# A change to a kernel

A Trainium2 kernel in raw Bass. Each change is traced through the code before it is run; then its result is given, and at the end why.

## The inputs

From the reference program:

~~~python
kernel_name = 'mk_dlrm_tower_d1_rec_r8_8f5d8a'
~~~

The reference program's inputs, by name, type and shape:

~~~text
dense_ctx: float32 [512, 16]
ids: int32 [512, 40]
tbl_0: float32 [1000, 64]
tbl_1: float32 [1250, 64]
tbl_2: float32 [1250, 64]
tbl_3: float32 [1250, 64]
tbl_4: float32 [125000, 64]
tbl_5: float32 [1000, 64]
tbl_6: float32 [125000, 64]
tbl_7: float32 [125000, 64]
tbl_8: float32 [1000, 64]
tbl_9: float32 [1250, 64]
tbl_10: float32 [1000, 64]
tbl_11: float32 [1000, 64]
tbl_12: float32 [1000, 64]
tbl_13: float32 [1250, 64]
tbl_14: float32 [1250, 64]
tbl_15: float32 [12500, 64]
tbl_16: float32 [1250, 64]
tbl_17: float32 [12500, 64]
tbl_18: float32 [12500, 64]
tbl_19: float32 [1000, 64]
tbl_20: float32 [1000, 64]
tbl_21: float32 [12500, 64]
tbl_22: float32 [1250, 64]
tbl_23: float32 [1000, 64]
tbl_24: float32 [1250, 64]
tbl_25: float32 [1000, 64]
tbl_26: float32 [12500, 64]
tbl_27: float32 [1000, 64]
tbl_28: float32 [1250, 64]
tbl_29: float32 [12500, 64]
tbl_30: float32 [12500, 64]
tbl_31: float32 [1250, 64]
tbl_32: float32 [1250, 64]
tbl_33: float32 [1000, 64]
tbl_34: float32 [1000, 64]
tbl_35: float32 [1000, 64]
tbl_36: float32 [1250, 64]
tbl_37: float32 [1250, 64]
tbl_38: float32 [1000, 64]
tbl_39: float32 [1250, 64]
W_top1: float32 [796, 512]
b_top1: float32 [512]
W_top2: float32 [512, 256]
b_top2: float32 [256]
W_top3: float32 [256, 1]
L0_rec_param: float32 [64, 780, 64]
~~~

## The kernel

This version passes the check below.

~~~python
from contextlib import ExitStack
import concourse.bass as bass
from concourse import mybir
P = 128
BATCH = 512
TABLES = 40
EMB = 64
DENSE = 16
HID1 = 512
HID2 = 256
BLOCKS = TABLES // 2
ROWBLKS = BATCH // P
QUAD = 32
F32 = mybir.dt.float32
F32R = mybir.dt.float32r
I32 = mybir.dt.int32
ALU = mybir.AluOpType
ACT = mybir.ActivationFunctionType
def plan_steps():
    steps, ends = [], []
    for m in range(BLOCKS):
        steps += [("cross", m, j) for j in range(m)] if m > 1 else [("cross", 0, 1)] * m
        if m % 2:
            steps.append(("diag", m - 1, m))
        ends.append(len(steps))
    return steps, ends
def tile_pairs():
    tiles = []
    for kind, m, j in plan_steps()[0]:
        if kind == "cross":
            tiles += [((2 * j, c), (2 * j + 1, c)) for c in (2 * m, 2 * m + 1)]
        else:
            tiles += [((2 * k, 2 * k + 1), None) for k in (m, j)]
    return tiles
def table_order(rows_of):
    first = [c for c, n in enumerate(rows_of) if n == LOOKUP_ROWS][:2 * LOOKED_UP_BLOCKS]
    assert len(first) == 2 * LOOKED_UP_BLOCKS
    return first + [c for c in range(len(rows_of)) if c not in first]
STEPS, BLOCK_END = plan_steps()
NSTEPS = len(STEPS)
CHUNK = 4
CHUNKS = NSTEPS // CHUNK
BATCH_STEPS = 4
ZTILES = 2 * P // QUAD * QUAD // 4
ZSTEPS = ZTILES // 2
ZCHUNKS = -(-NSTEPS // ZSTEPS)
DENSE_ROW = 8
def z_row(tile, odd):
    chunk, at = divmod(tile, ZTILES)
    return chunk * P + (at % 4) * QUAD + 2 * (at // 4) + odd
RAW_SLOTS = 3
W_SLOTS = 3
X_SLOTS = 3
V_SLOTS = 3
PROD_SLOTS = 8
LOOKED_UP_BLOCKS = 2
LOOKUP_ROWS = 1000
LOOKUP_CHUNKS = 8
LOOKUP_PARTS = LOOKUP_ROWS // LOOKUP_CHUNKS
HOT_SLOTS = 4
BLOCK_LEAD = 10
ROW_SLOTS = 4
def block_prep_at():
    at = {0: [0, 1]}
    for m in range(1, BLOCKS - 1):
        at.setdefault(max(BLOCK_END[m - 1], BLOCK_END[m] - BLOCK_LEAD), []).append(m + 1)
    return at
def chunk_prep_at():
    at = {0: [0, 1]}
    for k in range(2, CHUNKS):
        at.setdefault(CHUNK * (k - 2) + 1, []).append(k)
    return at
def dlrm_tower(nc, dense_t, ids, first_ids, tables, weights, w1, b1, w2, b2, w3, ident_in, row_no_in, out):
    assert NSTEPS % CHUNK == 0 and NSTEPS % BATCH_STEPS == 0
    prep_block, prep_chunk = block_prep_at(), chunk_prep_at()
    K1 = ZCHUNKS
    K2 = HID1 // P
    K3 = HID2 // P
    mlp_parts = [(1, k) for k in range(K1)] + [(2, k) for k in range(K2)]
    split_mlp_at = {2 * NSTEPS // 3 + 5 * i: part for i, part in enumerate(mlp_parts)}
    with ExitStack() as ctx:
        def sb(name, shape, dt):
            return ctx.enter_context(nc.sbuf_tensor(name, shape, dt))
        def sem(name):
            return ctx.enter_context(nc.semaphore(name))
        ident = sb("ident", [P, P + 2 * QUAD], F32)
        selector = sb("selector", [P, 2 * QUAD], F32)
        ids_sb = sb("ids_sb", [P, ROWBLKS, TABLES], I32)
        rows = sb("rows", [P, ROW_SLOTS, ROWBLKS, 2, EMB], F32)
        x_t = sb("x_t", [P, BLOCKS, BATCH], F32)
        x_split = sb("x_split", [P, 2, 2, BATCH], F32R)
        x_dup = sb("x_dup", [P, X_SLOTS, 2, 2, BATCH], F32R)
        raw = sb("raw", [P, RAW_SLOTS, CHUNK * P], F32)
        w_high = sb("w_high", [P, 2, CHUNK * P], F32R)
        w_low = sb("w_low", [P, 2, CHUNK * P], F32R)
        w_st = sb("w_st", [P, W_SLOTS, 2, CHUNK * P], F32R)
        prod = sb("prod", [P, PROD_SLOTS, 2, BATCH], F32)
        z_high = sb("z_high", [P, K1, BATCH], F32R)
        z_low = sb("z_low", [P, K1, BATCH], F32R)
        w3_sb = sb("w3_sb", [P, K3], F32)
        b1_sb = sb("b1_sb", [P, K2], F32)
        b2_sb = sb("b2_sb", [P, K3], F32)
        dense_sb = sb("dense_sb", [DENSE, BATCH], F32)
        row_no = sb("row_no", [P, LOOKUP_CHUNKS], F32)
        w1_raw = sb("w1_raw", [P, HID1], F32)
        w1_high = sb("w1_high", [P, K1, HID1], F32R)
        w1_low = sb("w1_low", [P, K1, HID1], F32R)
        w2_raw = w1_raw[:, 0:HID2]
        w2_high = sb("w2_high", [P, K2, HID2], F32R)
        w2_low = sb("w2_low", [P, K2, HID2], F32R)
        look_ids = prod[:, 0:LOOKED_UP_BLOCKS, :, :].bitcast(I32)
        look_rows = prod[:, LOOKED_UP_BLOCKS:2 * LOOKED_UP_BLOCKS, :, :]
        one_hot = prod[:, 2 * LOOKED_UP_BLOCKS:, :, :].rearrange("p a b n -> p (a b) n")
        assert 2 * LOOKED_UP_BLOCKS + HOT_SLOTS // 2 <= PROD_SLOTS and LOOKUP_CHUNKS * EMB == BATCH
        h1 = prod[:, 0:2, :, :].rearrange("p a b n -> p (a b) n")
        h1_high = x_dup[:, 0, :, :, :].rearrange("p a b n -> p (a b) n")
        h1_low = x_dup[:, 1, :, :, :].rearrange("p a b n -> p (a b) n")
        h2 = prod[:, 4, :, :]
        y_sb = prod[0:1, 5, 0, :]
        v_ps = ctx.enter_context(nc.psum_tensor("v_ps", [P, V_SLOTS, 2, BATCH], F32))
        z_ps = ctx.enter_context(nc.psum_tensor("z_ps", [P, BATCH], F32))
        t_ps = ctx.enter_context(nc.psum_tensor("t_ps", [P, BATCH], F32))
        h1_ps = v_ps[:, 0:2, :, :].rearrange("p a b n -> p (a b) n")
        h2_ps = v_ps[:, 2, :, :]
        y_ps = t_ps[0:1, :]
        look_ps = v_ps[:, V_SLOTS - 1, :, :]
        consts_loaded = sem("consts_loaded")
        ids_loaded = sem("ids_loaded")
        row_no_loaded = sem("row_no_loaded")
        mlp_loaded = sem("mlp_loaded")
        w1_loaded = sem("w1_loaded")
        w2_loaded = sem("w2_loaded")
        look_loaded = [sem(f"look_loaded{m}") for m in range(LOOKED_UP_BLOCKS)]
        one_hot_done = sem("one_hot_done")
        one_hot_used = sem("one_hot_used")
        gathered = [sem(f"gathered{m}") for m in range(BLOCKS)]
        transposed = sem("transposed")
        x_copied = sem("x_copied")
        x_low_done = sem("x_low_done")
        x_dup_moved = [sem(f"x_dup_moved{i}") for i in range(X_SLOTS)]
        raw_loaded = [sem(f"raw_loaded{i}") for i in range(RAW_SLOTS)]
        w_high_done = sem("w_high_done")
        w_st_high = sem("w_st_high")
        w_low_done = sem("w_low_done")
        w_low_moved = [sem(f"w_low_moved{i}") for i in range(W_SLOTS)]
        v_done = sem("v_done")
        prod_done = sem("prod_done")
        reduced = sem("reduced")
        z_high_done = sem("z_high_done")
        z_low_done = sem("z_low_done")
        w1_high_done = sem("w1_high_done")
        w1_low_done = sem("w1_low_done")
        w2_high_done = sem("w2_high_done")
        w2_low_done = sem("w2_low_done")
        h1_summed = sem("h1_summed")
        h1_done = sem("h1_done")
        h1_high_done = sem("h1_high_done")
        h1_low_done = sem("h1_low_done")
        h2_summed = sem("h2_summed")
        h2_done = sem("h2_done")
        y_summed = sem("y_summed")
        y_done = sem("y_done")
        y_stored = sem("y_stored")
        block = ctx.enter_context(nc.Block())
        def selector_at(tile):
            first = QUAD - 1 - 2 * (tile % ZTILES // 4)
            return selector[:, first:first + QUAD]
        @block.sync
        def _(sp):
            def load_raw(k):
                if k >= RAW_SLOTS:
                    sp.wait_ge(w_high_done, k - RAW_SLOTS + 1)
                    sp.wait_ge(w_st_high, 2 * (k - RAW_SLOTS + 1))
                    sp.wait_ge(w_low_done, k - RAW_SLOTS + 1)
                sp.dma_start(raw[:, k % RAW_SLOTS, :], weights[:, k * CHUNK * P:(k + 1) * CHUNK * P]) \
                    .then_inc(raw_loaded[k % RAW_SLOTS], 16)
            def move_low(k):
                sp.wait_ge(w_low_done, k + 1)
                if k >= W_SLOTS:
                    sp.wait_ge(v_done, CHUNK * (k - W_SLOTS + 1))
                sp.dma_start(w_st[EMB:P, k % W_SLOTS, 0, :].bitcast(F32), w_low[0:EMB, k % 2, :].bitcast(F32)) \
                    .then_inc(w_low_moved[k % W_SLOTS], 16)
                sp.dma_start(w_st[0:EMB, k % W_SLOTS, 1, :].bitcast(F32), w_low[EMB:P, k % 2, :].bitcast(F32)) \
                    .then_inc(w_low_moved[k % W_SLOTS], 16)
            def duplicate(m):
                sp.wait_ge(x_copied, 2 * (m + 1))
                sp.wait_ge(x_low_done, m + 1)
                if m >= X_SLOTS:
                    sp.wait_ge(v_done, BLOCK_END[(m - X_SLOTS) | 1])
                for half in range(2):
                    for table in range(2):
                        sp.dma_start(x_dup[half * EMB:(half + 1) * EMB, m % X_SLOTS, table, :, :].bitcast(F32),
                                     x_split[table * EMB:(table + 1) * EMB, m % 2, :, :].bitcast(F32)) \
                            .then_inc(x_dup_moved[m % X_SLOTS], 16)
            sp.dma_start(row_no[:, :], row_no_in).then_inc(row_no_loaded, 16)
            for m in range(LOOKED_UP_BLOCKS):
                sp.dma_start(look_ids[:, m, :, :].rearrange("p a n -> p (a n)"),
                             first_ids[m:m + 1, :].to_broadcast([P, 2 * BATCH])).then_inc(look_loaded[m], 16)
                for table in range(2):
                    sp.dma_start(look_rows[0:LOOKUP_PARTS, m, table, :],
                                 tables[2 * m + table].rearrange("(p k) e -> p (k e)", k=LOOKUP_CHUNKS)) \
                        .then_inc(look_loaded[m], 16)
                if m == 0:
                    load_raw(0)
            for k in range(1, RAW_SLOTS):
                load_raw(k)
            sp.dma_start(ident[:, :], ident_in[:, 0:P + 2 * QUAD]).then_inc(consts_loaded, 16)
            sp.dma_start(selector[:, :], ident_in[:, P + 2 * QUAD:]).then_inc(consts_loaded, 16)
            sp.dma_start(dense_sb[:, :], dense_t).then_inc(consts_loaded, 16)
            for t in range(NSTEPS):
                for k in prep_chunk.get(t, []):
                    if RAW_SLOTS <= k + RAW_SLOTS - 1 < CHUNKS:
                        load_raw(k + RAW_SLOTS - 1)
                    move_low(k)
                for m in prep_block.get(t, []):
                    duplicate(m)
                layer, k = split_mlp_at.get(t + 4, (0, 0))
                if layer:
                    src, dst, loaded, low_done = ((w1, w1_raw, w1_loaded, w1_low_done) if layer == 1 else
                                                  (w2, w2_raw, w2_loaded, w2_low_done))
                    if k >= 1:
                        sp.wait_ge(low_done, k)
                    elif layer == 2:
                        sp.wait_ge(w1_low_done, K1)
                    sp.dma_start(dst[:, :], src[k * P:(k + 1) * P, :]).then_inc(loaded, 16)
                if t == CHUNK:
                    sp.dma_start(b1_sb[:, :], b1).then_inc(mlp_loaded, 16)
                    sp.dma_start(b2_sb[:, :], b2).then_inc(mlp_loaded, 16)
                    sp.dma_start(w3_sb[:, :], w3).then_inc(mlp_loaded, 16)
            sp.wait_ge(y_done, 1)
            sp.dma_start(out, y_sb).then_inc(y_stored, 16)
            sp.wait_ge(y_stored, 16)
        @block.gpsimd
        def _(pool):
            def split_mlp_weights(part):
                layer, k = part
                sb_raw, high, low, high_done, low_done = (
                    (w1_raw, w1_high, w1_low, w1_high_done, w1_low_done) if layer == 1 else
                    (w2_raw, w2_high, w2_low, w2_high_done, w2_low_done))
                pool.wait_ge(high_done, k + 1)
                pool.tensor_tensor(low[:, k, :], sb_raw[:, :], high[:, k, :], ALU.subtract) \
                    .then_inc(low_done, 1)
            pool.dma_start(ids_sb[:, :, :], ids.rearrange("(k p) c -> p k c", p=P)).then_inc(ids_loaded, 16)
            pool.wait_ge(ids_loaded, 16)
            for m in range(LOOKED_UP_BLOCKS, BLOCKS):
                if m - ROW_SLOTS >= LOOKED_UP_BLOCKS:
                    pool.wait_ge(transposed, m - ROW_SLOTS + 1)
                for table in range(2):
                    for k in range(ROWBLKS):
                        c = 2 * m + table
                        pool.indirect_dma_start(
                            rows[:, m % ROW_SLOTS, k, table, :], None, tables[c],
                            bass.IndirectOffsetOnAxis(ap=ids_sb[:, k, c:c + 1], axis=0),
                        ).then_inc(gathered[m], 16)
            for part in mlp_parts:
                split_mlp_weights(part)
        @block.scalar
        def _(act):
            def split_chunk(k):
                act.wait_ge(raw_loaded[k % RAW_SLOTS], 16 * (k // RAW_SLOTS + 1))
                if k >= 2:
                    act.wait_ge(w_low_done, k - 1)
                nc.scalar.activation(w_high[:, k % 2, :], raw[:, k % RAW_SLOTS, :], ACT.Copy) \
                    .then_inc(w_high_done, 1)
                if k >= W_SLOTS:
                    act.wait_ge(v_done, CHUNK * (k - W_SLOTS + 1))
                for tile in range(2):
                    half = slice(tile * EMB, (tile + 1) * EMB)
                    nc.scalar.activation(w_st[half, k % W_SLOTS, tile, :], raw[half, k % RAW_SLOTS, :],
                                         ACT.Copy).then_inc(w_st_high, 1)
            def copy_block(m):
                src = look_ps[:, m, :] if m < LOOKED_UP_BLOCKS else t_ps[:, :]
                act.wait_ge(transposed, m + 1)
                nc.scalar.activation(x_t[:, m, :], src, ACT.Copy).then_inc(x_copied, 1)
                if m >= 2:
                    act.wait_ge(x_dup_moved[(m - 2) % X_SLOTS], 64 * ((m - 2) // X_SLOTS + 1))
                    act.wait_ge(x_low_done, m - 1)
                nc.scalar.activation(x_split[:, m % 2, 0, :], src, ACT.Copy).then_inc(x_copied, 1)
            def z_chunk(n):
                act.wait_ge(reduced, min((n + 1) * ZSTEPS, NSTEPS) // BATCH_STEPS)
                nc.scalar.activation(z_high[:, n, :], z_ps[:, :], ACT.Copy).then_inc(z_high_done, 1)
            for t in range(NSTEPS):
                for k in prep_chunk.get(t, []):
                    split_chunk(k)
                for m in prep_block.get(t, []):
                    copy_block(m)
                if t >= ZSTEPS + 4 and (t - 4) % ZSTEPS == 0:
                    z_chunk((t - 4) // ZSTEPS - 1)
                layer, k = split_mlp_at.get(t, (0, 0))
                if layer == 1:
                    act.wait_ge(w1_loaded, 16 * (k + 1))
                    nc.scalar.activation(w1_high[:, k, :], w1_raw[:, :], ACT.Copy).then_inc(w1_high_done, 1)
                if layer == 2:
                    act.wait_ge(w2_loaded, 16 * (k + 1))
                    nc.scalar.activation(w2_high[:, k, :], w2_raw[:, :], ACT.Copy).then_inc(w2_high_done, 1)
            z_chunk(ZCHUNKS - 1)
            act.wait_ge(mlp_loaded, 48)
            for i in range(K2):
                act.wait_ge(h1_summed, i + 1)
                nc.scalar.activation(h1[:, i, :], h1_ps[:, i, :], ACT.Relu, bias=b1_sb[:, i:i + 1]) \
                    .then_inc(h1_done, 1)
                nc.scalar.activation(h1_high[:, i, :], h1_ps[:, i, :], ACT.Relu, bias=b1_sb[:, i:i + 1]) \
                    .then_inc(h1_high_done, 1)
            for i in range(K3):
                act.wait_ge(h2_summed, i + 1)
                nc.scalar.activation(h2[:, i, :], h2_ps[:, i, :], ACT.Relu, bias=b2_sb[:, i:i + 1]) \
                    .then_inc(h2_done, 1)
            act.wait_ge(y_summed, 1)
            nc.scalar.activation(y_sb, y_ps, ACT.Copy).then_inc(y_done, 1)
        @block.vector
        def _(dve):
            def low_chunk(k):
                dve.wait_ge(w_high_done, k + 1)
                if k >= 2:
                    dve.wait_ge(w_low_moved[(k - 2) % W_SLOTS], 32 * ((k - 2) // W_SLOTS + 1))
                nc.vector.tensor_tensor(w_low[:, k % 2, :], raw[:, k % RAW_SLOTS, :], w_high[:, k % 2, :],
                                        ALU.subtract).then_inc(w_low_done, 1)
            def low_block(m):
                dve.wait_ge(x_copied, 2 * (m + 1))
                if m >= 2:
                    dve.wait_ge(x_dup_moved[(m - 2) % X_SLOTS], 64 * ((m - 2) // X_SLOTS + 1))
                nc.vector.tensor_tensor(x_split[:, m % 2, 1, :], x_t[:, m, :], x_split[:, m % 2, 0, :],
                                        ALU.subtract).then_inc(x_low_done, 1)
            def z_chunk(n):
                dve.wait_ge(z_high_done, n + 1)
                nc.vector.tensor_tensor(z_low[:, n, :], z_ps[:, :], z_high[:, n, :], ALU.subtract) \
                    .then_inc(z_low_done, 1)
            def multiply(t):
                kind, m, j = STEPS[t]
                dve.wait_ge(v_done, t + 1)
                if t >= PROD_SLOTS:
                    dve.wait_ge(reduced, (t - PROD_SLOTS) // BATCH_STEPS + 1)
                if j > m:
                    dve.wait_ge(x_copied, 2 * j + 1)
                if kind == "cross":
                    x = x_t[:, j, :].unsqueeze(1).to_broadcast([P, 2, BATCH])
                else:
                    x = x_t[:, m:m + 2, :]
                nc.vector.tensor_tensor(prod[:, t % PROD_SLOTS, :, :], v_ps[:, t % V_SLOTS, :, :], x,
                                        ALU.mult).then_inc(prod_done, 1)
            def one_hots(m, chunks):
                dve.wait_ge(look_loaded[m], 48)
                for k in chunks:
                    for table in range(2):
                        n = 2 * (m * LOOKUP_CHUNKS + k) + table
                        at = n - 2 * m * LOOKUP_CHUNKS
                        if at >= HOT_SLOTS:
                            dve.wait_ge(one_hot_used, n - HOT_SLOTS + 1 - m)
                        elif m >= 1:
                            dve.wait_ge(transposed, m)
                        nc.vector.tensor_scalar(one_hot[:, n % HOT_SLOTS, :], look_ids[:, m, table, :],
                                                row_no[:, k:k + 1], None, ALU.is_equal) \
                            .then_inc(one_hot_done, 1)
            dve.wait_ge(row_no_loaded, 16)
            one_hots(0, range(LOOKUP_CHUNKS))
            for t in range(NSTEPS):
                for k in prep_chunk.get(t, []):
                    low_chunk(k)
                for m in prep_block.get(t, []):
                    if m + 1 < LOOKED_UP_BLOCKS:
                        one_hots(m + 1, range(LOOKUP_CHUNKS // 2))
                    low_block(m)
                    if m + 1 < LOOKED_UP_BLOCKS:
                        one_hots(m + 1, range(LOOKUP_CHUNKS // 2, LOOKUP_CHUNKS))
                if t >= ZSTEPS + 4 and (t - 4) % ZSTEPS == 0:
                    z_chunk((t - 4) // ZSTEPS - 1)
                multiply(t)
            z_chunk(ZCHUNKS - 1)
            for i in range(K2):
                dve.wait_ge(h1_done, i + 1)
                dve.wait_ge(h1_high_done, i + 1)
                nc.vector.tensor_tensor(h1_low[:, i, :], h1[:, i, :], h1_high[:, i, :], ALU.subtract) \
                    .then_inc(h1_low_done, 1)
        @block.tensor
        def _(pe):
            def look_up_block(m):
                pe.wait_ge(look_loaded[m], 48)
                for k in range(LOOKUP_CHUNKS):
                    for table in range(2):
                        n = 2 * (m * LOOKUP_CHUNKS + k) + table
                        pe.wait_ge(one_hot_done, n + 1)
                        last = nc.tensor.matmul(
                            look_ps[table * EMB:(table + 1) * EMB, m, :],
                            look_rows[0:LOOKUP_PARTS, m, table, k * EMB:(k + 1) * EMB],
                            one_hot[0:LOOKUP_PARTS, n % HOT_SLOTS, :],
                            start=(k == 0), stop=(k == LOOKUP_CHUNKS - 1))
                        if k < LOOKUP_CHUNKS - 1 or table == 0:
                            last.then_inc(one_hot_used, 1)
                last.then_inc(transposed, 1)
            def transpose_block(m):
                if m == LOOKED_UP_BLOCKS:
                    pe.wait_ge(consts_loaded, 48)
                pe.wait_ge(gathered[m], 16 * 2 * ROWBLKS)
                if m > LOOKED_UP_BLOCKS:
                    pe.wait_ge(x_copied, 2 * m)
                for k in range(ROWBLKS):
                    last = nc.tensor.transpose(
                        t_ps[:, k * P:(k + 1) * P],
                        rows[:, m % ROW_SLOTS, k, :, :].rearrange("p c e -> p (c e)"),
                        ident[:, QUAD:QUAD + P])
                last.then_inc(transposed, 1)
            def bilinear(t):
                kind, m, j = STEPS[t]
                k, at = divmod(t, CHUNK)
                if at == 0:
                    pe.wait_ge(w_st_high, 2 * (k + 1))
                    pe.wait_ge(w_low_moved[k % W_SLOTS], 32 * (k // W_SLOTS + 1))
                newest = m if kind == "cross" else j
                pe.wait_ge(x_dup_moved[newest % X_SLOTS], 64 * (newest // X_SLOTS + 1))
                if t >= V_SLOTS:
                    pe.wait_ge(prod_done, t - V_SLOTS + 1)
                elif t == V_SLOTS - 1:
                    pe.wait_ge(x_copied, 2 * LOOKED_UP_BLOCKS)
                for tile in range(2):
                    blk, table = (m, tile) if kind == "cross" else ((m, j)[tile], 1)
                    for part in range(2):
                        last = nc.tensor.matmul(
                            v_ps[:, t % V_SLOTS, tile, :],
                            w_st[:, k % W_SLOTS, tile, at * P:(at + 1) * P],
                            x_dup[:, blk % X_SLOTS, table, part, :],
                            start=(part == 0), stop=(part == 1))
                last.then_inc(v_done, 1)
            def reduce_batch(n):
                t0 = n * BATCH_STEPS
                chunk = t0 // ZSTEPS
                pe.wait_ge(prod_done, t0 + BATCH_STEPS)
                if t0 % ZSTEPS == 0 and chunk >= 1:
                    pe.wait_ge(z_high_done, chunk)
                    pe.wait_ge(z_low_done, chunk)
                tiles = min(ZTILES, 2 * NSTEPS - chunk * ZTILES)
                for i in range(2 * BATCH_STEPS):
                    step, tile = t0 + i // 2, 2 * t0 + i
                    quad = tile % 4
                    at = tile % ZTILES
                    dense_follows = quad == 0 and chunk == ZCHUNKS - 1
                    last = nc.tensor.matmul(z_ps[quad * QUAD:(quad + 1) * QUAD, :], selector_at(tile),
                                            prod[:, step % PROD_SLOTS, i % 2, :],
                                            start=(at < 4), stop=(at >= tiles - 4 and not dense_follows))
                if t0 == NSTEPS - BATCH_STEPS:
                    last = nc.tensor.matmul(z_ps[0:QUAD, :],
                                            ident[0:DENSE, QUAD - DENSE_ROW:2 * QUAD - DENSE_ROW],
                                            dense_sb[:, :], start=False, stop=True)
                last.then_inc(reduced, 1)
            for t in range(NSTEPS):
                for m in prep_block.get(t, []):
                    if m < LOOKED_UP_BLOCKS:
                        look_up_block(m)
                    else:
                        transpose_block(m)
                bilinear(t)
                if t >= V_SLOTS and (t - V_SLOTS) % BATCH_STEPS == BATCH_STEPS - 1:
                    reduce_batch((t - V_SLOTS) // BATCH_STEPS)
            for n in range((NSTEPS - 1 - V_SLOTS - BATCH_STEPS + 1) // BATCH_STEPS + 1, NSTEPS // BATCH_STEPS):
                reduce_batch(n)
            def layer(out_ps, w_hi, w_lo, in_hi, in_lo, chunks, in_ready, summed):
                for n in range(chunks):
                    if in_ready is not None:
                        in_ready(n)
                    for p, (w, x) in enumerate(((w_hi, in_hi), (w_lo, in_hi), (w_hi, in_lo))):
                        last = nc.tensor.matmul(out_ps, w(n), x(n), start=(n == 0 and p == 0),
                                                stop=(n == chunks - 1 and p == 2))
                last.then_inc(summed, 1)
            pe.wait_ge(prod_done, NSTEPS)
            pe.wait_ge(w1_high_done, K1)
            pe.wait_ge(w1_low_done, K1)
            def z_ready(n):
                pe.wait_ge(z_high_done, n + 1)
                pe.wait_ge(z_low_done, n + 1)
            def h1_ready(n):
                pe.wait_ge(h1_high_done, n + 1)
                pe.wait_ge(h1_low_done, n + 1)
            for i in range(K2):
                cols = slice(i * P, (i + 1) * P)
                layer(h1_ps[:, i, :], lambda n: w1_high[:, n, cols], lambda n: w1_low[:, n, cols],
                      lambda n: z_high[:, n, :], lambda n: z_low[:, n, :], K1, z_ready if i == 0 else None,
                      h1_summed)
            pe.wait_ge(w2_high_done, K2)
            pe.wait_ge(w2_low_done, K2)
            for i in range(K3):
                cols = slice(i * P, (i + 1) * P)
                layer(h2_ps[:, i, :], lambda n: w2_high[:, n, cols], lambda n: w2_low[:, n, cols],
                      lambda n: h1_high[:, n, :], lambda n: h1_low[:, n, :], K2, h1_ready if i == 0 else None,
                      h2_summed)
            pe.wait_ge(mlp_loaded, 48)
            pe.wait_ge(x_copied, 2 * BLOCKS)
            for n in range(K3):
                pe.wait_ge(h2_done, n + 1)
                last = nc.tensor.matmul(y_ps, w3_sb[:, n:n + 1], h2[:, n, :], start=(n == 0),
                                        stop=(n == K3 - 1))
            last.then_inc(y_summed, 1)
def kernel(**inputs):
    import numpy as np
    import concourse.bacc as bacc
    from concourse.bass_utils import run_bass_kernel_spmd
    pair_of = {}
    for r in range(TABLES - 1):
        for c in range(r + 1, TABLES):
            pair_of[(r, c)] = len(pair_of)
    tiles = tile_pairs()
    table_at = table_order([inputs[f"tbl_{c}"].shape[0] for c in range(TABLES)])
    places = {a: i for i, a in enumerate(table_at)}
    assert sorted(places) == list(range(TABLES))
    def pair(rc):
        a, b = table_at[rc[0]], table_at[rc[1]]
        return pair_of[(min(a, b), max(a, b))], a > b
    param = np.asarray(inputs["L0_rec_param"]).transpose(1, 0, 2)
    npairs = param.shape[0]
    both_ways = np.concatenate([param, param.transpose(0, 2, 1), np.zeros((1, EMB, EMB), param.dtype)])
    order = np.array([[2 * npairs if rc is None else pair(rc)[0] + npairs * pair(rc)[1] for rc in t]
                      for t in tiles])
    weights = both_ways[order.reshape(NSTEPS, 2, 2)]
    weights = np.ascontiguousarray(weights.transpose(1, 3, 0, 2, 4).reshape(P, NSTEPS * P))
    w_top1 = np.asarray(inputs["W_top1"])
    w1 = np.zeros((ZCHUNKS * P, HID1), w_top1.dtype)
    for t, pairs in enumerate(tiles):
        for odd, rc in enumerate(pairs):
            if rc is not None:
                w1[z_row(t, odd)] = w_top1[pair(rc)[0]]
    dense_at = (ZCHUNKS - 1) * P + DENSE_ROW
    w1[dense_at:dense_at + DENSE] = w_top1[npairs:]
    consts = np.zeros((P, P + 4 * QUAD), np.float32)
    consts[:, QUAD:QUAD + P] = np.eye(P, dtype=np.float32)
    consts[0:EMB, P + 2 * QUAD + QUAD - 1] = 1.0
    consts[EMB:P, P + 2 * QUAD + QUAD] = 1.0
    arrays = {
        "dense_t": np.ascontiguousarray(np.asarray(inputs["dense_ctx"]).T),
        "ids": np.ascontiguousarray(np.asarray(inputs["ids"])[:, table_at]),
        "first_ids": np.ascontiguousarray(
            np.asarray(inputs["ids"]).T[table_at[:2 * LOOKED_UP_BLOCKS]].reshape(LOOKED_UP_BLOCKS, -1)),
        "weights": weights,
        "w1": w1,
        "b1": np.ascontiguousarray(np.asarray(inputs["b_top1"]).reshape(-1, P).T),
        "w2": np.ascontiguousarray(inputs["W_top2"]),
        "b2": np.ascontiguousarray(np.asarray(inputs["b_top2"]).reshape(-1, P).T),
        "w3": np.ascontiguousarray(np.asarray(inputs["W_top3"]).reshape(-1, P).T),
        "consts": consts,
        "row_numbers": np.arange(P * LOOKUP_CHUNKS, dtype=np.float32).reshape(P, LOOKUP_CHUNKS),
    }
    for c in range(TABLES):
        arrays[f"tbl_{c}"] = np.ascontiguousarray(inputs[f"tbl_{c}"])
    nc = bacc.Bacc("TRN2", target_bir_lowering=False, num_devices=1)
    dram = {name: nc.dram_tensor(name, a.shape, mybir.dt.from_np(a.dtype), kind="ExternalInput").ap()
            for name, a in arrays.items()}
    y = nc.dram_tensor("y", (1, BATCH), F32, kind="ExternalOutput").ap()
    dlrm_tower(nc, dram["dense_t"], dram["ids"], dram["first_ids"], [dram[f"tbl_{c}"] for c in table_at],
               dram["weights"],
               dram["w1"], dram["b1"], dram["w2"], dram["b2"], dram["w3"], dram["consts"], dram["row_numbers"], y)
    result = run_bass_kernel_spmd(nc, [arrays], core_ids=[0])
    return result.results[0]["y"].reshape(BATCH, 1)
~~~

## The check

Each version is built for the chip and then run in the instruction-level simulator with its race detector on. The run must end, and the outputs must be finite and agree with the reference within bounds. A version can fail by a data race, a semaphore race, a deadlock, NaN or inf, wrong values, a read of memory that it has not written, or a refusal by the build. The simulator fills memory that was never written with NaN and refuses most reads of bytes that still belong to an earlier tile.

## Change 1, to the kernel above

~~~diff
--- before.py
+++ after.py
@@ -33,9 +33,10 @@
             tiles += [((2 * k, 2 * k + 1), None) for k in (m, j)]
     return tiles
 def table_order(rows_of):
-    first = [c for c, n in enumerate(rows_of) if n == LOOKUP_ROWS][:2 * LOOKED_UP_BLOCKS]
-    assert len(first) == 2 * LOOKED_UP_BLOCKS
-    return first + [c for c in range(len(rows_of)) if c not in first]
+    first = [c for c, n in enumerate(rows_of) if n == LOOKUP_ROWS][:2 * len(LOOKED_UP)]
+    assert len(first) == 2 * len(LOOKED_UP)
+    others = [c for c in range(len(rows_of)) if c not in first]
+    return [(first if place // 2 in LOOKED_UP else others).pop(0) for place in range(len(rows_of))]
 STEPS, BLOCK_END = plan_steps()
 NSTEPS = len(STEPS)
 CHUNK = 4
@@ -53,17 +54,18 @@
 X_SLOTS = 3
 V_SLOTS = 3
 PROD_SLOTS = 8
-LOOKED_UP_BLOCKS = 2
+LOOKED_UP = (0, 3)
 LOOKUP_ROWS = 1000
 LOOKUP_CHUNKS = 8
 LOOKUP_PARTS = LOOKUP_ROWS // LOOKUP_CHUNKS
 HOT_SLOTS = 4
 BLOCK_LEAD = 10
+RAMP_LEAD = 4
 ROW_SLOTS = 4
 def block_prep_at():
-    at = {0: [0, 1]}
-    for m in range(1, BLOCKS - 1):
-        at.setdefault(max(BLOCK_END[m - 1], BLOCK_END[m] - BLOCK_LEAD), []).append(m + 1)
+    at = {0: [0, 1], 1: [2], 2: [3]}
+    for m in range(4, BLOCKS):
+        at.setdefault(max(BLOCK_END[m - 2], BLOCK_END[m - 1] - (RAMP_LEAD if m < 9 else BLOCK_LEAD)), []).append(m)
     return at
 def chunk_prep_at():
     at = {0: [0, 1]}
@@ -108,10 +110,10 @@
         w2_raw = w1_raw[:, 0:HID2]
         w2_high = sb("w2_high", [P, K2, HID2], F32R)
         w2_low = sb("w2_low", [P, K2, HID2], F32R)
-        look_ids = prod[:, 0:LOOKED_UP_BLOCKS, :, :].bitcast(I32)
-        look_rows = prod[:, LOOKED_UP_BLOCKS:2 * LOOKED_UP_BLOCKS, :, :]
-        one_hot = prod[:, 2 * LOOKED_UP_BLOCKS:, :, :].rearrange("p a b n -> p (a b) n")
-        assert 2 * LOOKED_UP_BLOCKS + HOT_SLOTS // 2 <= PROD_SLOTS and LOOKUP_CHUNKS * EMB == BATCH
+        look_ids = prod[:, 0:PROD_SLOTS:4, :, :].bitcast(I32)
+        look_rows = prod[:, 1:PROD_SLOTS:4, :, :]
+        one_hot = prod[:, PROD_SLOTS - HOT_SLOTS // 2:, :, :].rearrange("p a b n -> p (a b) n")
+        assert BLOCK_END[LOOKED_UP[1] - 1] <= 4 and PROD_SLOTS == 8 and LOOKUP_CHUNKS * EMB == BATCH
         h1 = prod[:, 0:2, :, :].rearrange("p a b n -> p (a b) n")
         h1_high = x_dup[:, 0, :, :, :].rearrange("p a b n -> p (a b) n")
         h1_low = x_dup[:, 1, :, :, :].rearrange("p a b n -> p (a b) n")
@@ -123,20 +125,21 @@
         h1_ps = v_ps[:, 0:2, :, :].rearrange("p a b n -> p (a b) n")
         h2_ps = v_ps[:, 2, :, :]
         y_ps = t_ps[0:1, :]
-        look_ps = v_ps[:, V_SLOTS - 1, :, :]
+        look_ps = z_ps[:, :]
         consts_loaded = sem("consts_loaded")
         ids_loaded = sem("ids_loaded")
         row_no_loaded = sem("row_no_loaded")
         mlp_loaded = sem("mlp_loaded")
         w1_loaded = sem("w1_loaded")
         w2_loaded = sem("w2_loaded")
-        look_loaded = [sem(f"look_loaded{m}") for m in range(LOOKED_UP_BLOCKS)]
+        look_loaded = [sem(f"look_loaded{m}") for m in LOOKED_UP]
         one_hot_done = sem("one_hot_done")
         one_hot_used = sem("one_hot_used")
         gathered = [sem(f"gathered{m}") for m in range(BLOCKS)]
         transposed = sem("transposed")
         x_copied = sem("x_copied")
         x_low_done = sem("x_low_done")
+        x_own_done = sem("x_own_done")
         x_dup_moved = [sem(f"x_dup_moved{i}") for i in range(X_SLOTS)]
         raw_loaded = [sem(f"raw_loaded{i}") for i in range(RAW_SLOTS)]
         w_high_done = sem("w_high_done")
@@ -187,24 +190,26 @@
                 sp.wait_ge(x_low_done, m + 1)
                 if m >= X_SLOTS:
                     sp.wait_ge(v_done, BLOCK_END[(m - X_SLOTS) | 1])
-                for half in range(2):
-                    for table in range(2):
-                        sp.dma_start(x_dup[half * EMB:(half + 1) * EMB, m % X_SLOTS, table, :, :].bitcast(F32),
-                                     x_split[table * EMB:(table + 1) * EMB, m % 2, :, :].bitcast(F32)) \
-                            .then_inc(x_dup_moved[m % X_SLOTS], 16)
+                for table in (1, 0):
+                    other = slice((1 - table) * EMB, (2 - table) * EMB)
+                    sp.dma_start(x_dup[other, m % X_SLOTS, table, :, :].bitcast(F32),
+                                 x_split[table * EMB:(table + 1) * EMB, m % 2, :, :].bitcast(F32)) \
+                        .then_inc(x_dup_moved[m % X_SLOTS], 16)
+            def load_look_up(i):
+                for table in range(2):
+                    sp.dma_start(look_ids[:, i, table, :],
+                                 first_ids[2 * i + table:2 * i + table + 1, :].to_broadcast([P, BATCH])) \
+                        .then_inc(look_loaded[i], 16)
+                    sp.dma_start(look_rows[0:LOOKUP_PARTS, i, table, :],
+                                 tables[2 * LOOKED_UP[i] + table].rearrange("(p k) e -> p (k e)", k=LOOKUP_CHUNKS)) \
+                        .then_inc(look_loaded[i], 16)
             sp.dma_start(row_no[:, :], row_no_in).then_inc(row_no_loaded, 16)
-            for m in range(LOOKED_UP_BLOCKS):
-                sp.dma_start(look_ids[:, m, :, :].rearrange("p a n -> p (a n)"),
-                             first_ids[m:m + 1, :].to_broadcast([P, 2 * BATCH])).then_inc(look_loaded[m], 16)
-                for table in range(2):
-                    sp.dma_start(look_rows[0:LOOKUP_PARTS, m, table, :],
-                                 tables[2 * m + table].rearrange("(p k) e -> p (k e)", k=LOOKUP_CHUNKS)) \
-                        .then_inc(look_loaded[m], 16)
-                if m == 0:
-                    load_raw(0)
+            load_look_up(0)
+            load_raw(0)
+            sp.dma_start(ident[:, :], ident_in[:, 0:P + 2 * QUAD]).then_inc(consts_loaded, 16)
+            load_look_up(1)
             for k in range(1, RAW_SLOTS):
                 load_raw(k)
-            sp.dma_start(ident[:, :], ident_in[:, 0:P + 2 * QUAD]).then_inc(consts_loaded, 16)
             sp.dma_start(selector[:, :], ident_in[:, P + 2 * QUAD:]).then_inc(consts_loaded, 16)
             sp.dma_start(dense_sb[:, :], dense_t).then_inc(consts_loaded, 16)
             for t in range(NSTEPS):
@@ -242,8 +247,10 @@
                     .then_inc(low_done, 1)
             pool.dma_start(ids_sb[:, :, :], ids.rearrange("(k p) c -> p k c", p=P)).then_inc(ids_loaded, 16)
             pool.wait_ge(ids_loaded, 16)
-            for m in range(LOOKED_UP_BLOCKS, BLOCKS):
-                if m - ROW_SLOTS >= LOOKED_UP_BLOCKS:
+            for m in range(BLOCKS):
+                if m in LOOKED_UP:
+                    continue
+                if m >= ROW_SLOTS:
                     pool.wait_ge(transposed, m - ROW_SLOTS + 1)
                 for table in range(2):
                     for k in range(ROWBLKS):
@@ -269,13 +276,24 @@
                     nc.scalar.activation(w_st[half, k % W_SLOTS, tile, :], raw[half, k % RAW_SLOTS, :],
                                          ACT.Copy).then_inc(w_st_high, 1)
             def copy_block(m):
-                src = look_ps[:, m, :] if m < LOOKED_UP_BLOCKS else t_ps[:, :]
+                src = look_ps if m in LOOKED_UP else t_ps[:, :]
                 act.wait_ge(transposed, m + 1)
                 nc.scalar.activation(x_t[:, m, :], src, ACT.Copy).then_inc(x_copied, 1)
                 if m >= 2:
-                    act.wait_ge(x_dup_moved[(m - 2) % X_SLOTS], 64 * ((m - 2) // X_SLOTS + 1))
+                    act.wait_ge(x_dup_moved[(m - 2) % X_SLOTS], 32 * ((m - 2) // X_SLOTS + 1))
                     act.wait_ge(x_low_done, m - 1)
                 nc.scalar.activation(x_split[:, m % 2, 0, :], src, ACT.Copy).then_inc(x_copied, 1)
+            def own_halves(m):
+                if m >= X_SLOTS:
+                    act.wait_ge(v_done, BLOCK_END[(m - X_SLOTS) | 1])
+                for part in range(2):
+                    if part == 1:
+                        act.wait_ge(x_low_done, m + 1)
+                    for table in (1, 0):
+                        half = slice(table * EMB, (table + 1) * EMB)
+                        src = (look_ps if m in LOOKED_UP else t_ps) if part == 0 else x_split[:, m % 2, 1, :]
+                        nc.scalar.activation(x_dup[half, m % X_SLOTS, table, part, :], src[half, :],
+                                             ACT.Copy).then_inc(x_own_done, 1)
             def z_chunk(n):
                 act.wait_ge(reduced, min((n + 1) * ZSTEPS, NSTEPS) // BATCH_STEPS)
                 nc.scalar.activation(z_high[:, n, :], z_ps[:, :], ACT.Copy).then_inc(z_high_done, 1)
@@ -284,6 +302,7 @@
                     split_chunk(k)
                 for m in prep_block.get(t, []):
                     copy_block(m)
+                    own_halves(m)
                 if t >= ZSTEPS + 4 and (t - 4) % ZSTEPS == 0:
                     z_chunk((t - 4) // ZSTEPS - 1)
                 layer, k = split_mlp_at.get(t, (0, 0))
@@ -318,7 +337,8 @@
             def low_block(m):
                 dve.wait_ge(x_copied, 2 * (m + 1))
                 if m >= 2:
-                    dve.wait_ge(x_dup_moved[(m - 2) % X_SLOTS], 64 * ((m - 2) // X_SLOTS + 1))
+                    dve.wait_ge(x_dup_moved[(m - 2) % X_SLOTS], 32 * ((m - 2) // X_SLOTS + 1))
+                    dve.wait_ge(x_own_done, 4 * (m - 1))
                 nc.vector.tensor_tensor(x_split[:, m % 2, 1, :], x_t[:, m, :], x_split[:, m % 2, 0, :],
                                         ALU.subtract).then_inc(x_low_done, 1)
             def z_chunk(n):
@@ -338,17 +358,17 @@
                     x = x_t[:, m:m + 2, :]
                 nc.vector.tensor_tensor(prod[:, t % PROD_SLOTS, :, :], v_ps[:, t % V_SLOTS, :, :], x,
                                         ALU.mult).then_inc(prod_done, 1)
-            def one_hots(m, chunks):
-                dve.wait_ge(look_loaded[m], 48)
+            def one_hots(i, chunks):
+                dve.wait_ge(look_loaded[i], 64)
                 for k in chunks:
                     for table in range(2):
-                        n = 2 * (m * LOOKUP_CHUNKS + k) + table
-                        at = n - 2 * m * LOOKUP_CHUNKS
+                        at = 2 * k + table
+                        n = 2 * i * LOOKUP_CHUNKS + at
                         if at >= HOT_SLOTS:
-                            dve.wait_ge(one_hot_used, n - HOT_SLOTS + 1 - m)
-                        elif m >= 1:
-                            dve.wait_ge(transposed, m)
-                        nc.vector.tensor_scalar(one_hot[:, n % HOT_SLOTS, :], look_ids[:, m, table, :],
+                            dve.wait_ge(one_hot_used, n - HOT_SLOTS + 1 - i)
+                        elif i >= 1:
+                            dve.wait_ge(transposed, LOOKED_UP[i - 1] + 1)
+                        nc.vector.tensor_scalar(one_hot[:, n % HOT_SLOTS, :], look_ids[:, i, table, :],
                                                 row_no[:, k:k + 1], None, ALU.is_equal) \
                             .then_inc(one_hot_done, 1)
             dve.wait_ge(row_no_loaded, 16)
@@ -357,11 +377,13 @@
                 for k in prep_chunk.get(t, []):
                     low_chunk(k)
                 for m in prep_block.get(t, []):
-                    if m + 1 < LOOKED_UP_BLOCKS:
-                        one_hots(m + 1, range(LOOKUP_CHUNKS // 2))
+                    if m == 1:
+                        one_hots(1, range(4))
+                    elif m == 2:
+                        one_hots(1, range(4, 6))
+                    elif m == 3:
+                        one_hots(1, range(6, LOOKUP_CHUNKS))
                     low_block(m)
-                    if m + 1 < LOOKED_UP_BLOCKS:
-                        one_hots(m + 1, range(LOOKUP_CHUNKS // 2, LOOKUP_CHUNKS))
                 if t >= ZSTEPS + 4 and (t - 4) % ZSTEPS == 0:
                     z_chunk((t - 4) // ZSTEPS - 1)
                 multiply(t)
@@ -373,26 +395,30 @@
                     .then_inc(h1_low_done, 1)
         @block.tensor
         def _(pe):
-            def look_up_block(m):
-                pe.wait_ge(look_loaded[m], 48)
-                for k in range(LOOKUP_CHUNKS):
+            def look_up_block(i, chunks):
+                pe.wait_ge(look_loaded[i], 64)
+                if i >= 1:
+                    pe.wait_ge(x_copied, 2 * (LOOKED_UP[i - 1] + 1))
+                    pe.wait_ge(x_own_done, 4 * LOOKED_UP[i - 1] + 2)
+                for k in chunks:
                     for table in range(2):
-                        n = 2 * (m * LOOKUP_CHUNKS + k) + table
+                        n = 2 * (i * LOOKUP_CHUNKS + k) + table
                         pe.wait_ge(one_hot_done, n + 1)
                         last = nc.tensor.matmul(
-                            look_ps[table * EMB:(table + 1) * EMB, m, :],
-                            look_rows[0:LOOKUP_PARTS, m, table, k * EMB:(k + 1) * EMB],
+                            look_ps[table * EMB:(table + 1) * EMB, :],
+                            look_rows[0:LOOKUP_PARTS, i, table, k * EMB:(k + 1) * EMB],
                             one_hot[0:LOOKUP_PARTS, n % HOT_SLOTS, :],
                             start=(k == 0), stop=(k == LOOKUP_CHUNKS - 1))
-                        if k < LOOKUP_CHUNKS - 1 or table == 0:
-                            last.then_inc(one_hot_used, 1)
-                last.then_inc(transposed, 1)
+                        done = k == LOOKUP_CHUNKS - 1 and table == 1
+                        last.then_inc(transposed if done else one_hot_used, 1)
             def transpose_block(m):
-                if m == LOOKED_UP_BLOCKS:
+                if m == 1:
                     pe.wait_ge(consts_loaded, 48)
                 pe.wait_ge(gathered[m], 16 * 2 * ROWBLKS)
-                if m > LOOKED_UP_BLOCKS:
-                    pe.wait_ge(x_copied, 2 * m)
+                if m > 1:
+                    before = m - 2 if m - 1 in LOOKED_UP else m - 1
+                    pe.wait_ge(x_copied, 2 * (before + 1))
+                    pe.wait_ge(x_own_done, 4 * before + 2)
                 for k in range(ROWBLKS):
                     last = nc.tensor.transpose(
                         t_ps[:, k * P:(k + 1) * P],
@@ -406,11 +432,10 @@
                     pe.wait_ge(w_st_high, 2 * (k + 1))
                     pe.wait_ge(w_low_moved[k % W_SLOTS], 32 * (k // W_SLOTS + 1))
                 newest = m if kind == "cross" else j
-                pe.wait_ge(x_dup_moved[newest % X_SLOTS], 64 * (newest // X_SLOTS + 1))
+                pe.wait_ge(x_own_done, 4 * (newest + 1))
+                pe.wait_ge(x_dup_moved[newest % X_SLOTS], 32 * (newest // X_SLOTS + 1))
                 if t >= V_SLOTS:
                     pe.wait_ge(prod_done, t - V_SLOTS + 1)
-                elif t == V_SLOTS - 1:
-                    pe.wait_ge(x_copied, 2 * LOOKED_UP_BLOCKS)
                 for tile in range(2):
                     blk, table = (m, tile) if kind == "cross" else ((m, j)[tile], 1)
                     for part in range(2):
@@ -443,10 +468,14 @@
                 last.then_inc(reduced, 1)
             for t in range(NSTEPS):
                 for m in prep_block.get(t, []):
-                    if m < LOOKED_UP_BLOCKS:
-                        look_up_block(m)
+                    if m == LOOKED_UP[0]:
+                        look_up_block(0, range(LOOKUP_CHUNKS))
+                    elif m == LOOKED_UP[1]:
+                        look_up_block(1, range(LOOKUP_CHUNKS // 2, LOOKUP_CHUNKS))
                     else:
                         transpose_block(m)
+                    if m == 1:
+                        look_up_block(1, range(LOOKUP_CHUNKS // 2))
                 bilinear(t)
                 if t >= V_SLOTS and (t - V_SLOTS) % BATCH_STEPS == BATCH_STEPS - 1:
                     reduce_batch((t - V_SLOTS) // BATCH_STEPS)
@@ -526,7 +555,7 @@
         "dense_t": np.ascontiguousarray(np.asarray(inputs["dense_ctx"]).T),
         "ids": np.ascontiguousarray(np.asarray(inputs["ids"])[:, table_at]),
         "first_ids": np.ascontiguousarray(
-            np.asarray(inputs["ids"]).T[table_at[:2 * LOOKED_UP_BLOCKS]].reshape(LOOKED_UP_BLOCKS, -1)),
+            np.asarray(inputs["ids"]).T[[table_at[2 * m + i] for m in LOOKED_UP for i in range(2)]]),
         "weights": weights,
         "w1": w1,
         "b1": np.ascontiguousarray(np.asarray(inputs["b_top1"]).reshape(-1, P).T),
~~~

### Trace

1. The diff, in order.
   - `table_order`: tables of 1000 rows go to places of blocks in `LOOKED_UP = (0, 3)`.
   - `block_prep_at`: new times, `RAMP_LEAD`.
   - `look_ids`, `look_rows`, `one_hot`: new slots of `prod`. `look_ps` moves from `v_ps` to `z_ps`.
   - New semaphore `x_own_done`. `duplicate` makes two DMAs, not four. `load_look_up` makes four DMAs per block, with `ident` earlier.
   - gpsimd skips blocks 0 and 3.
   - ACT: `own_halves`. DVE: `low_block` waits and a spread of `one_hots`.
   - PE: `look_up_block` in halves, `transpose_block` waits, `bilinear` waits, one wait removed.
   - Host: `first_ids` is [4, 512].

2. Schedule. `BLOCK_END` runs 0, 2, 4, 8, 12, 18, 24, 32, 40, 50, 60, 72, and so on to NSTEPS = 200. Preparation times: blocks 0 and 1 at t=0, 2 at 1, 3 at 2, 4 at max(4, 4)=4, 5 at 8, 6 at max(12, 14)=14, 7 at 20, 8 at 28, 9 at max(32, 30)=32, 10 at 40. Block m is first used at `BLOCK_END[m-1]`, so every block comes in time, in block order. `transposed` on PE therefore counts blocks in order: 1 from the lookup of block 0, 2 and 3 from the transposes of blocks 1 and 2, 4 from the second lookup half at t=2, 5 from block 4.

3. Host data. Places 0, 1, 6, 7 take the first four 1000-row tables. `tables[2 * LOOKED_UP[i] + table]` gives places 0, 1, 6, 7, and `first_ids` rows 0..3 follow the same order, read as `2 * i + table`. `ascontiguousarray` wraps the fancy index. Weights and W1 rows follow `table_at`. Consistent.

4. Overlay on `prod`. `0:8:4` is slots 0 and 4 (ids), `1:8:4` slots 1 and 5 (rows), `one_hot` slots 6 and 7.
   - Does a multiply overwrite live lookup data? multiply(0) writes slot 0 after `v_done` ≥ 1, and PE reached that past every block-0 one-hot.
   - multiply(1) hits the rows of block 0, whose matmuls precede bilinear(1); the Trainium skill's TensorE page states that matmuls start and complete in program order.
   - Block 3's one-hots end at t=2 on DVE and its matmuls before bilinear(2). Slots 4 to 7 are first overwritten by multiplies 4 to 7, each after `v_done` ≥ 5. The lifetimes do not meet.

5. One-hot counts. Block 0 gives 15 increments of `one_hot_used`, its last matmul giving `transposed` instead. Block 3's tile n (16..30) brings the count to n.
   - A write of tile n at `at >= 4` needs tile n-4 consumed: n - 4 + 1 - 1 = n-4. Exact.
   - Tiles 16..19 wait for `transposed` ≥ 1, which covers 12..15.
   - PE's first half uses 16..23, reaching 23. DVE at t=1 writes 24..27 needing 20..23, available. At t=2 it writes 28..31 needing 24..27, which PE supplies in the second half.

6. Can the startup deadlock?
   - DVE runs all block-0 one-hots, then chunks 0 and 1, `low_block(0)`, tiles 16..23, `low_block(1)`.
   - PE runs lookup 0, transpose 1, then the half lookup, waiting for `x_copied` ≥ 2 and `x_own_done` ≥ 2. ACT gives these in `copy_block(0)` and part 0 of `own_halves(0)`, needing only `transposed` ≥ 1.
   - ACT's part 1 waits for `x_low_done` ≥ 1; DVE's `low_block(0)` needs `x_copied` ≥ 2, already given. ACT then takes block 1 on `transposed` ≥ 2, given before PE's half lookup.
   - `bilinear(0)` needs `x_own_done` ≥ 4 and `x_dup_moved[0]` ≥ 32; SP's `duplicate(0)` follows `move_low(0)` and `move_low(1)`, whose low chunks precede.
   - t=1: transpose 2 needs `x_own_done` ≥ 6; `bilinear(1)` needs 8 and `x_dup_moved[1]` ≥ 32.
   - t=2: PE's second half needs tiles 28..31, which DVE writes after multiply(1), that is after `v_done` ≥ 2, already behind PE. `duplicate(3)` and `own_halves(3)` also need `v_done` ≥ 2. Every wait points backwards.

7. Later waits for `v_done`. Block 5 at t=8 needs 8; block 6 at 14 needs 8; block 7 at 20 needs 18; block 9 at 32 needs 32; block 11 at 50 needs 50. PE has issued those steps before its own t. At a middle trip ACT's part 1 waits for the same block's `low_block`, which needs `x_own_done` ≥ 4*(m-1), block m-2 only. `z_chunk` follows these on both engines. No cycle.

8. `x_dup`. ACT writes the half equal to `table`, SP the other half, for both tables and parts; together they cover all four, without overlap. Is the old block still read? Both wait for `v_done` at `BLOCK_END[(m-3)|1]`, and block m-3 is stationed in PE work only up to that step. Block 0 is used as the moving operand in steps 0 and 1, hence 2. `bilinear` waits for `x_own_done` ≥ 4*(newest+1) and for the DMA count. Two DMAs give 32, and a slot's next pair is issued only after `v_done` values that imply PE saw the previous 32, so no increment of a later block can satisfy an earlier wait.

9. `x_split`. Part 0 is rewritten after the DMA of m-2 and `x_low_done` ≥ m-1. `own_halves` takes its part 0 from PSUM, not from here. Part 1 gained an ACT reader, and `low_block` now waits `x_own_done` ≥ 4*(m-1), all four of block m-2. Closed.

10. PSUM. Does PE overwrite `t_ps` or `z_ps` while ACT's added copies read?
    - Transposes: before block 4, the last user of `t_ps` is block 2, `before` = 2, giving `x_copied` ≥ 6 and `x_own_done` ≥ 10 = 8 + 2. Right. Block 2 waits for 4 and 6; block 5 for 10 and 18.
    - `reduce_batch(0)` starts `z_ps` at t=6 and names no wait for ACT's reads of block 3. But bilinear(4), cross(3, 0), at t=4 waited for `x_own_done` ≥ 16, after both copies and both part-0 reads. ScalarE is strict FIFO by the Trainium skill's PSUM page.
    - At the end `y_ps` reuses `t_ps`; bilinear of block 19 waited for `x_own_done` ≥ 80.

11. Accumulation in `z_ps`. The two lookup groups write partitions 0-63 and 64-127, different quadrants, so interleaved `start` flags do not clear each other; the Trainium skill's PSUM page makes the region bank × quadrants. Between the halves PE writes only `v_ps` and `t_ps`. The first reduce matmuls start each quadrant anew. The removed wait at t=2 guarded `v_ps` slot 2 as `look_ps`, which it no longer is.

12. gpsimd. Block m ≥ 4 waits for `transposed` ≥ m-3, the reader of slot m%4. Blocks 1 and 2 need none; blocks 4 and 7 take slots no gather of 0 or 3 used.

13. Loads and legality. `look_loaded[i]` gets four DMAs, 64. `consts_loaded` is waited in full at 48 before transpose 1. ACT reads PSUM or SBUF and writes F32R in SBUF, start partitions 0 or 64, same on both sides. No buffer grew.

14. Forecast: no fault found. The riskiest new access is ACT's reading of `z_ps` for block 3 beside the first reduction; bilinear(4)'s `pe.wait_ge(x_own_done, 4 * (newest + 1))` closes it. A pass is expected.

Verdict before the run: it passes the check (chance of passing: 91 in 100).

### Result

The version passed the check.

## Why change 1 passed

A near version failed with a data race:

~~~text
RaceCondition: Single-core race (core 0)
READ(x_split) without proper synchronization with prior op WRITE(x_split) which is Activation instruction #8, but this READ is only synchronized with Activation instructions through #0.
Prior Instruction I-1062 : ACT Activation out=[dt.float32r@x_split_set:[[2048, 128], [1, 512]]] in=[dt.float32@z_ps_set:[[512, 128], [1, 512]], 0, 1, 0] func=ActivationFunctionType.Copy  update:S[x_copied]++1
Current Instruction I-1063 : ACT Activation out=[dt.float32r@x_dup_set+394240:[[6144, 64], [1, 512]]] in=[dt.float32r@x_split_set+131072:[[2048, 64], [1, 512]], 0, 1, 0] func=ActivationFunctionType.Copy  update:S[x_own_done]++1
~~~

From that version to this one:

~~~diff
--- before.py
+++ after.py
@@ -292,6 +292,7 @@
                     for table in (1, 0):
                         half = slice(table * EMB, (table + 1) * EMB)
-                        nc.scalar.activation(x_dup[half, m % X_SLOTS, table, part, :],
-                                             x_split[half, m % 2, part, :], ACT.Copy).then_inc(x_own_done, 1)
+                        src = (look_ps if m in LOOKED_UP else t_ps) if part == 0 else x_split[:, m % 2, 1, :]
+                        nc.scalar.activation(x_dup[half, m % X_SLOTS, table, part, :], src[half, :],
+                                             ACT.Copy).then_inc(x_own_done, 1)
             def z_chunk(n):
                 act.wait_ge(reduced, min((n + 1) * ZSTEPS, NSTEPS) // BATCH_STEPS)
@@ -399,4 +400,5 @@
                 if i >= 1:
                     pe.wait_ge(x_copied, 2 * (LOOKED_UP[i - 1] + 1))
+                    pe.wait_ge(x_own_done, 4 * LOOKED_UP[i - 1] + 2)
                 for k in chunks:
                     for table in range(2):
@@ -415,5 +417,7 @@
                 pe.wait_ge(gathered[m], 16 * 2 * ROWBLKS)
                 if m > 1:
-                    pe.wait_ge(x_copied, 2 * (m - 1 if m - 1 in LOOKED_UP else m))
+                    before = m - 2 if m - 1 in LOOKED_UP else m - 1
+                    pe.wait_ge(x_copied, 2 * (before + 1))
+                    pe.wait_ge(x_own_done, 4 * before + 2)
                 for k in range(ROWBLKS):
                     last = nc.tensor.transpose(
~~~

The easiest place to break was `own_halves(m)`, which follows `copy_block(m)` on the same engine. `copy_block` ends by writing `x_split[:, m % 2, 0, :]`, and before part 0 of `own_halves` ScalarE does not wait for that write, only for an older block's `v_done` where `m >= X_SLOTS`. A read of those bytes there would follow its writer in program order only.

The line that keeps it right is `src = (look_ps if m in LOOKED_UP else t_ps) if part == 0 else x_split[:, m % 2, 1, :]`. Part 0 reads PSUM, which `act.wait_ge(transposed, m + 1)` already covers. Part 1 reads VectorE's output after `act.wait_ge(x_low_done, m + 1)`.

The near version read `x_split[half, m % 2, part, :]`. Its message pairs I-1062, the write of `x_split` from `z_ps`, with I-1063, the read at offset 131072 = 64 × 2048: partition 64, slot 0, part 0. That is block 0, table 1. The rule comes from the message: the reader is synchronised with Activation instructions only through #0, while the writer is #8.

Moving the reads to PSUM makes them readers that PE must respect. The added `x_own_done` waits, `4 * LOOKED_UP[i - 1] + 2` and `4 * before + 2`, count exactly the two part-0 copies. PSUM reads without those waits: not run.

On a chip. No chip run of this version is shown, and a pass in the simulator leaves that open.

The trace in hindsight. The forecast was right. Step 9 decided it with "`own_halves` takes its part 0 from PSUM, not from here", but it never stated the hazard this avoids: ScalarE reading its own preceding write with no semaphore between. Step 10 then closed the cost of that choice; its counts recompute: block 2 waits for 4 and 6, block 4 for 6 and 10, block 5 for 10 and 18. Step 14 ranked `z_ps` at the first reduction as riskiest; that place is closed as stated, since cross(3, 0) waits for 16. The passing run settles the doubts on deadlock, on the `prod` overlay and on PSUM reuse for the simulator only.

To carry over. When a change adds an instruction that reads what the same engine has just written, look for a semaphore between the two, or another source already waited for. If the read moves to PSUM, check that the next PE writer waits for it too.
